# A change to a kernel

A Trainium2 kernel in raw Bass. Each change is traced through the code before it is run; then its result is given, and at the end why.

## The inputs

From the reference program:

~~~python
kernel_name = 'mk_flamingo_gated_d1_seqx_r4_e39b7e'
~~~

The reference program's inputs, by name, type and shape:

~~~text
x: float32 [8, 512, 256]
ctx_1024: float32 [8, 1601, 256]
g_xattn: float32 [1]
g_ffn: float32 [1]
L0_xattn_Wq: float32 [256, 256]
L0_xattn_Wk: float32 [256, 256]
L0_xattn_Wv: float32 [256, 256]
L0_xattn_Wo: float32 [256, 256]
L0_ffn_router_w: float32 [8, 256]
L0_ffn_w1: float32 [8, 256, 1024]
L0_ffn_w2: float32 [8, 1024, 256]
~~~

## The kernel

This version passes the check below. Parts that the changes do not touch are left out, as marked.

~~~python
from contextlib import ExitStack
import numpy as np
import concourse.bass as bass
from concourse import mybir
ALU = mybir.AluOpType
ACT = mybir.ActivationFunctionType
AX = mybir.AxisListType
F32 = mybir.dt.float32
BF16 = mybir.dt.bfloat16
I32 = mybir.dt.int32
U32 = mybir.dt.uint32
SP_ENGINE = mybir.EngineType.SP
DVE_ENGINE = mybir.EngineType.DVE
P = 128
B, N, D = 8, 512, 256
L = 1601
H = 16
DH = D // H
E, HID = 8, 1024
EPS = 1e-5
PLAN_STEPS = 18
KC = D // P
NT = N // P
LT = (L + P - 1) // P
GH = 4
G = H // GH
STEPS = G * LT
UNITS = 2 * STEPS
RING = 4
SLOTS = 3
# ... lines 31 to 34 left out
KCOLS = [(L * i) // KCHUNK for i in range(KCHUNK + 1)]
# ... lines 36 to 38 left out
TOKENS = B * N
ROW = D + 2
BLK = 128
REGION = TOKENS + BLK
SPARE = E * REGION
NBLK = (2 * TOKENS) // BLK + E - 1
HC = HID // P
# ... lines 46 to 58 left out
FIRST_BATCH_FILL_AT = {
# ... lines 60 to 77 left out
OUT = 9
STATS_X = (7, 11, 12, 13)
CENTRE_X = 17
class Iteration:
    def __init__(self, b, tail=True, cur=True, nxt=True):
        self.b, self.tail, self.cur, self.next = b, tail, cur, nxt
        has = {"tail": tail, "cur": cur, "next": nxt}
        self.ahead = nxt and not (b + 2 >= B)
        self.table = FIRST_BATCH_FILL_AT if b == 0 else FILL_AT
        order = [self.table[s] for s in sorted(self.table) if has[self.table[s][0]]]
        self.number = {(name, i): n for n, (_, name, i) in enumerate(order)}
# ... lines 89 to 95 stand in the diff
        kind, name, i = self.table[s]
        return (name, i) if {"tail": self.tail, "cur": self.cur, "next": self.next}[kind] else None
    def halves(self, s):
        now, after = self.fill(s), self.fill(s + 1)
# ... lines 100 to 105 left out
    def chunk(self, name, i):
        c = i if name == "q" else KC + i
        return c, ORDER.index(c), columns(name, i)
    def made(self, name, i):
        return self.base + self.number[(name, i)] + 1
def columns(name, i):
    return N if name == "q" else KCOLS[i % KCHUNK + 1] - KCOLS[i % KCHUNK]
def over_batches(eng, run):
    run(Iteration(0, tail=False))
# ... lines 115 to 121 stand in the diff
def wait_apart(eng, sem, value, passed):
    eng.wait_ge(sem, value)
    eng.sem_inc(passed, 1)
class Chain:
    def __init__(self, eng, sem, before):
        self.eng, self.sem, self.n, self.any = eng, sem, before, False
    def __call__(self, ins):
        self.n, self.any = self.n + 1, True
        ins.then_inc(self.sem, 1)
    def settle(self):
        if self.any:
            self.eng.wait_ge(self.sem, self.n)
# ... lines 134 to 138 left out
def attention_and_routing(nc, ctx, block, keep, x, ctx_t, g_xattn, g_ffn, wq_t, wk_t, wv_t, wo_t, router_t,
                          w1, w2, out, routed, q_parts_dram, k_parts_dram):
    ident, tri, ones, pad_row, plan = (keep[name] for name in ("ident", "tri", "ones", "pad_row", "plan"))
    w1_all, w2_all, pads_in, expert_in = (keep[name] for name in ("w1_all", "w2_all", "pads_in", "expert_in"))
    x_rows = x.rearrange("b (t p) c -> b p t c", p=P)
    out_rows = out[0:TOKENS, :].rearrange("(b t p) c -> b p t c", p=P, t=NT)
    ctx_rows = ctx_t.rearrange("b (k p) l -> b p k l", p=P)
    def sb(name, shape, dt=F32):
        return ctx.enter_context(nc.sbuf_tensor(name, shape, dt))
    def sem(name):
        return ctx.enter_context(nc.semaphore(name))
# ... lines 150 to 162 left out
    x_in, attn = (room[:, i, :].rearrange("p (t c) -> p t c", t=NT) for i in (0, 2))
    x_t, attn_t = (room[:, i, :].rearrange("p (k n) -> p k n", k=KC) for i in (1, 3))
    x2 = sb("x2", [P, NT, D])
    routed_rows = sb("routed_rows", [P, 2, NT, ROW])
    parts = sb("parts", [P, 2, 3, N], BF16)
    resid = sb("resid", [P, 2, N])
    o_acc = sb("o_acc", [P, N])
    row_t = sb("row_t", [P, KC, N])
    projections = sb("projections", [P, 4, KC, D])
    wq_sb, wk_sb, wv_sb, wo_sb = (projections[:, i, :, :] for i in range(4))
    router_sb = sb("router_sb", [P, KC, E])
    gx = sb("gx", [P, 1])
    gf = sb("gf", [P, 1])
    tgx = sb("tgx", [P, 1])
    tgf = sb("tgf", [P, 1])
# ... lines 178 to 180 left out
    rden = sb("rden", [P, NT, GH])
# ... lines 182 to 184 left out
    stats2 = sb("stats2", [P, NT, 6])
    mv2 = sb("mv2", [P, NT, 2])
    rstd2 = sb("rstd2", [P, 2, NT])
    minus_half = sb("minus_half", [P, NT])
    prob = sb("prob", [P, 3, NT, E])
    one_hot = sb("one_hot", [P, 2, NT, E])
    tmp = sb("tmp", [P, 2, NT, E])
    zero = sb("zero", [P, 1])
    top = sb("top", [P, 8, NT])
    chosen = sb("chosen", [P, NT, E])
    seen_at = sb("seen_at", [P, NT, E])
    slot = sb("slot", [P, NT, E])
    region_at = sb("region_at", [P, E])
    first_of = sb("first_of", [P, E])
    token = sb("token", [P, NT])
    place = sb("place", [P, 2, NT], U32)
    seen = sb("seen", [P, E])
# ... lines 202 to 209 left out
    past = sb("past", [P, NBLK, E])
    expert_f = sb("expert_f", [P, NBLK])
    first_f = sb("first_f", [P, NBLK])
# ... lines 213 to 218 stand in the diff
    def early_bank(n):
        return (*(scores[:, i, :] for i in range(2 * SLOTS)), spare[:, :], acc[:, :])[n % BANKS_EARLY]
    wq_in, wk_in, wv_in, wo_in = (sem(f"{w}_in") for w in ("wq", "wk", "wv", "wo"))
# ... lines 222 to 225 left out
    stack_in = [sem(f"stack_in_{g}") for g in range(G)]
    x_loaded = sem("x_loaded")
    ctx_loaded = sem("ctx_loaded")
    x2_loaded = sem("x2_loaded")
    scores_ready = sem("scores_ready")
    negmax_ready = sem("negmax_ready")
    exp_done = sem("exp_done")
    rz_ready = sem("rz_ready")
    vz_ready = sem("vz_ready")
    pv_done = sem("pv_done")
    acc_taken = sem("acc_taken")
    fill_ready = sem("fill_ready")
    fill_taken = sem("fill_taken")
# ... lines 239 to 247 left out
    parts_stored = [sem(f"parts_stored_{i}") for i in range(2)]
# ... lines 249 to 252 left out
    rden_ready = sem("rden_ready")
    stats2_done = sem("stats2_done")
    mv2_ready = sem("mv2_ready")
    rstd2_step = sem("rstd2_step")
    rows_ready = sem("rows_ready")
    logits_max = sem("logits_max")
    route_exp = sem("route_exp")
    route_step = sem("route_step")
    place_step = sem("place_step")
    rows_out = sem("rows_out")
    x2_stored = sem("x2_stored")
    centred1 = sem("centred1")
    centred2 = sem("centred2")
# ... lines 266 to 274 stand in the diff
    def load_w1(eng, e):
        eng.dma_start(w1_all[:, e * KC * HID:(e + 1) * KC * HID].rearrange("p (k h) -> p k h", k=KC),
                      w1[e].rearrange("(k p) h -> p k h", p=P)).then_inc(expert_in[e], 16)
    def load_q_block(eng, arrived, b, g, blk):
        eng.dma_start(q_stack[slice(blk, P, BLOCKS), g, :, :],
                      q_parts_dram[b % 2, Q_PART[blk], g * GH * DH:(g + 1) * GH * DH, :].rearrange(
                          "(h c) n -> c h n", c=DH)).then_inc(arrived[g], 16)
    def stacks_by(b, g):
        return b * LOADS - (16 * BLOCKS if b > 0 and g < len(early_q_in) else 0)
    def load_k_block(eng, b, g, blk):
        eng.dma_start(k_stack[slice(blk, P, BLOCKS), g, :, :],
                      k_parts_dram[b % 2, K_PART[blk], g * GH * DH:(g + 1) * GH * DH, :].rearrange(
                          "(h c) n -> c h n", c=DH)).then_inc(stack_in[g], 16)
# ... lines 288 to 294 left out
            m, i = i // KCHUNK, i % KCHUNK
            eng.dma_start(k_parts_dram[0, :, m * P:(m + 1) * P, KCOLS[i]:KCOLS[i + 1]].rearrange("s p n -> p s n"),
                          early_parts[:, at, :, 0:KCOLS[i + 1] - KCOLS[i]]).then_inc(early_stored[at], 16)
# ... lines 298 to 304 stand in the diff
            b = it.b
            sp.wait_ge(parts_ready, (b + 1) * CHUNKS + ORDER.index(c) + 1)
            if c < KC:
                sp.dma_start(q_parts_dram[(b + 1) % 2, :, c * P:(c + 1) * P, :].rearrange("s p n -> p s n"),
                             parts[:, c % 2, :, :]).then_inc(parts_stored[c % 2], 16)
            else:
                m, i = (c - KC) // KCHUNK, (c - KC) % KCHUNK
                n = KCOLS[i + 1] - KCOLS[i]
                sp.dma_start(k_parts_dram[(b + 1) % 2, :, m * P:(m + 1) * P, KCOLS[i]:KCOLS[i + 1]].rearrange("s p n -> p s n"),
                             parts[:, c % 2, :, 0:n]).then_inc(parts_stored[c % 2], 16)
# ... lines 315 to 324 left out
        def first():
            halfway = KCOLS[KCHUNK // 2]
            sp.dma_start(x_in[:, :, :], x_rows[0]).then_inc(x_loaded, 16)
            sp.dma_start(wk_sb[:, :, :], wk_t.rearrange("(k p) n -> p k n", p=P)).then_inc(wk_in, 16)
            for half, cols in enumerate((slice(0, halfway), slice(halfway, L))):
                sp.dma_start(ctx_sb[:, :, cols], ctx_rows[0][:, :, cols]).then_inc(early_ctx[half], 16)
            for w_sb, w, w_in in ((wv_sb, wv_t, wv_in), (wo_sb, wo_t, wo_in), (router_sb, router_t, wo_in)):
                sp.dma_start(w_sb[:, :, :], w.rearrange("(k p) n -> p k n", p=P)).then_inc(w_in, 16)
            for i in range(KCHUNK):
                store_early(sp, "k", i)
            stored_early(sp, *(("k", i) for i in range(KCHUNK)))
            for blk in range(BLOCKS):
                load_k_block(sp, 0, 0, blk)
            for i in range(KCHUNK, 2 * KCHUNK):
                store_early(sp, "k", i)
            store_early(sp, "q", 1)
            for blk in range(BLOCKS):
                load_k_block(sp, 0, 1, blk)
            sp.wait_ge(early_copied, KC)
            sp.dma_start(x_in[:, :, :], x_rows[1]).then_inc(x_loaded, 16)
            stored_early(sp, ("q", 1), *(("k", i) for i in range(KCHUNK, 2 * KCHUNK)))
            load_stacks(0, 2)
        def run(it):
# ... lines 348 to 365 left out
            if it.cur:
# ... lines 367 to 369 left out
                sp.dma_start(x2[:, :, :], x_rows[b]).then_inc(x2_loaded, 16)
            if it.ahead:
                load_x(it)
            if it.next:
                stores = CHUNKS // 2 * 16
                store_parts(it, 0)
                wait_apart(sp, parts_stored[0], (b + 1) * stores, passed_sp)
                wait_apart(sp, parts_stored[1], (b + 1) * stores - 16, passed_sp)
                sp.wait_ge(scores_ready, b * UNITS + 2 * LT)
                load_stacks(b + 1, 0)
                store_parts(it, 1)
                wait_apart(sp, parts_stored[1], (b + 1) * stores, passed_sp)
                for g in range(1, G - 1):
                    sp.wait_ge(scores_ready, b * UNITS + (g + 1) * 2 * LT)
# ... lines 384 to 396 stand in the diff
            at = nc.values_load(plan[0:1, e + 2 * NBLK:e + 2 * NBLK + 1], engines=[SP_ENGINE], min_val=0, max_val=SPARE)
            sp.dma_start(routed[bass.ds(at, BLK), :], pad_row[:, :]).then_inc(pads_in, 16)
        sp.wait_ge(x2_stored, B * 16)
    @block.tensor
    def _(pe):
        def turn_x(bank, i):
            for t in range(NT):
                mm = pe.transpose(bank[:, t * P:(t + 1) * P], x_in[:, t, i * P:(i + 1) * P], ident[:, :])
            return mm
        def project_q(bank, i, halves):
            for k in halves:
                mm = pe.matmul(bank[:, :], wq_sb[:, k, i * P:(i + 1) * P], x_t[:, k, :], start=(k == 0), stop=(k == KC - 1))
            return mm
        def project_k(bank, i, halves):
            m, c = i // KCHUNK, i % KCHUNK
            for k in halves:
                mm = pe.matmul(bank[:, 0:KCOLS[c + 1] - KCOLS[c]], wk_sb[:, k, m * P:(m + 1) * P],
                               ctx_sb[:, k, KCOLS[c]:KCOLS[c + 1]], start=(k == 0), stop=(k == KC - 1))
            return mm
        def project_v(bank, i, halves):
            for lt in (2 * i + h for h in halves if 2 * i + h < LT):
                r = rows_of(lt)
                for k in range(KC):
                    mm = pe.matmul(bank[0:r, (lt % 2) * D:(lt % 2 + 1) * D], ctx_sb[:, k, lt * P:lt * P + r],
                                   wv_sb[:, k, :], start=(k == 0), stop=(k == KC - 1))
            return mm
        def first():
# ... lines 424 to 426 left out
            for n, (name, i) in enumerate(EARLY):
# ... lines 428 to 447 left out
                if name == "k":
                    mm = project_k(bank, i, (0, 1))
                elif name == "q":
                    mm = project_q(bank, i, (0, 1))
# ... lines 452 to 456 left out
        def fill(it, name, i, halves):
# ... lines 458 to 493 left out
            elif name == "logits":
                for t in range(NT // 2, NT):
                    for k in range(KC):
                        mm = pe.matmul(spare[:, t * E:(t + 1) * E], row_t[:, k, t * P:(t + 1) * P],
                                       router_sb[:, k, :], start=(k == 0), stop=(k == KC - 1))
            else:
                pe.wait_ge(route_step, b * ROUTE_STEPS)
                pe.matmul(spare[:, 0:NT * E], tri[:, :], chosen[:, :, :], start=True, stop=False)
                mm = pe.matmul(spare[:, 0:NT * E], ones[:, :], seen_at[:, :, :], start=False, stop=True)
# ... lines 503 to 510 left out
        def unit_scores(b, s, p):
# ... lines 512 to 524 left out
            for j in (2 * p, 2 * p + 1):
                r = rows_of(lt)
                mm = pe.matmul(scores[0:r, 2 * (u % SLOTS) + j % 2, :], k_stack[:, g, j, lt * P:lt * P + r],
                               q_stack[:, g, j, :], start=True, stop=True)
            mm.then_inc(scores_ready, 1)
        def weigh(b, s):
            lt = s % LT
            r = rows_of(lt)
            pe.wait_ge(vz_ready, b * STEPS + s + 1)
            if lt == 0:
                wait(pe, acc_taken, b * G + s // LT)
            for j in range(GH):
                mm = pe.matmul(acc[32 * j:32 * j + 32, :], vz[0:r, s % RING, j, :], probs[0:r, s % RING, j, :],
                               start=(lt == 0), stop=(lt == LT - 1))
            mm.then_inc(pv_done, 1)
        def run(it):
            for s in range(STEPS):
                if it.cur:
                    unit_scores(it.b, s, 0)
                for f, halves in it.halves(s):
                    fill(it, *f, halves)
                if it.tail and s == LOGITS - 1:
                    first_logits(it)
                if it.cur:
                    unit_scores(it.b, s, 1)
                if s >= 2 and it.cur:
                    weigh(it.b, s - 2)
# ... lines 552 to 561 stand in the diff
            act.dma_start(wq_sb[:, :, :], wq_t.rearrange("(k p) n -> p k n", p=P)).then_inc(wq_in, 16)
            for g_sb, g_in in ((gx, g_xattn), (gf, g_ffn)):
                act.dma_start(g_sb[:, :], g_in.partition_broadcast(P)).then_inc(gates_in, 16)
            act.wait_ge(dve_setup, DVE_SETUP)
            act.wait_ge(gates_in, 32)
            act.activation(tgx[:, :], gx[:, :], ACT.Tanh).then_inc(tanh_ready, 1)
            act.activation(tgf[:, :], gf[:, :], ACT.Tanh).then_inc(tanh_ready, 1)
            for n, (name, i) in enumerate(EARLY):
                act.wait_ge(early_ready, n + 1)
                bank = early_bank(n)
                if name in ("q", "k"):
                    cols = columns(name, i)
                    act.activation(early_parts[:, EARLY_SPLIT.index((name, i)), 0, 0:cols], bank[:, 0:cols], ACT.Copy,
                                   scale=D ** -0.5 if name == "q" else 1.0).then_inc(high_ready, 1)
                elif name == "x_turn":
                    act.copy(x_t[:, i, :], bank[:, :]).then_inc(early_copied, 1)
                else:
                    act.copy(v_ones[:, 0, 2 * i:2 * i + 2, :, 0:DH],
                             bank[:, :].rearrange("p (t h c) -> p t h c", t=2, h=H)).then_inc(early_copied, 1)
        def take(it, name, i):
            b = it.b
            if name in ("q", "k"):
# ... lines 584 to 586 left out
                act.activation(parts[:, c % 2, 0, 0:n], spare[:, 0:n], ACT.Copy,
                               scale=D ** -0.5 if name == "q" else 1.0).then_inc(high_ready, 1)
            elif name in ("v", "own_v"):
                act.wait_ge(fill_ready, it.made(name, i))
                if (name, i) == ("v", 0) and b > 0:
                    act.wait_ge(vz_ready, b * STEPS)
                m = min(2, LT - 2 * i)
                r = rows_of(2 * i) if m == 1 else P
                act.copy(v_ones[0:r, (b + 1 if name == "v" else b) % 2, 2 * i:2 * i + m, :, 0:DH],
                         spare[0:r, 0:m * D].rearrange("p (t h c) -> p t h c", t=m, h=H)).then_inc(fill_taken, 1)
            elif name == "x_turn":
                act.wait_ge(fill_ready, it.made(name, i))
                act.copy(x_t[:, i, :], spare[:, :]).then_inc(fill_taken, 1)
# ... lines 600 to 618 stand in the diff
                        if s * GH * N < (at + 1) * EARLY_PART and at * EARLY_PART < (s + 1) * GH * N:
                            act.wait_ge(early_stored[at], 16)
                if s < STEPS - 1 and it.fill(s) and it.fill(s)[0] != "logits":
                    take(it, *it.fill(s))
                if s == LOGITS + 1 and it.tail:
                    take(it, "logits", 0)
                if not it.cur:
                    continue
                for p in range(2):
# ... lines 628 to 630 left out
                    act.wait_ge(negmax_ready, b * UNITS + u + 1)
                    if p == 0:
                        wait(act, pv_done, b * STEPS + s - RING + 1)
                    for j in (2 * p, 2 * p + 1):
                        e = act.activation(probs[0:r, s % RING, j, :], scores[0:r, 2 * (u % SLOTS) + j % 2, :],
                                           ACT.Exp, bias=negmax[0:r, u % 4, j % 2:j % 2 + 1],
                                           accum_out=z[0:r, s % RING, j:j + 1])
                    e.then_inc(exp_done, 1)
                if s == STEPS - 1 and it.fill(s):
# ... lines 640 to 645 stand in the diff
                            (zero[:, :], 0.0), (seen[:, :], 0.0), (ones_e[:, :], 1.0)):
            dve.memset(tile, value).then_inc(dve_setup, 1)
        for e in range(E):
            dve.memset(region_at[:, e:e + 1], float(e * REGION)).then_inc(dve_setup, 1)
            dve.memset(first_of[:, e:e + 1], float(E - e)).then_inc(dve_setup, 1)
        dve.wait_ge(dve_setup, DVE_SETUP)
        def bc(ap):
            return ap.unsqueeze(2).to_broadcast([P, NT, E])
        def pick(chain, k, values, free):
            chain(dve.tensor_reduce(top[:, k, :], values, AX.X, ALU.max))
            yield
            chain(dve.tensor_tensor(tmp[:, 0, :, :], values, bc(top[:, k, :]), ALU.is_equal))
            yield
            chain(dve.tensor_tensor(tmp[:, 0, :, :], tmp[:, 0, :, :],
                                    first_of[:, :].unsqueeze(1).to_broadcast([P, NT, E]), ALU.mult))
            yield
            chain(dve.tensor_reduce(top[:, free, :], tmp[:, 0, :, :], AX.X, ALU.max))
            yield
            chain(dve.tensor_tensor(one_hot[:, k, :, :], tmp[:, 0, :, :], bc(top[:, free, :]), ALU.is_equal))
            yield
        def first():
            dve.wait_ge(x_loaded, 16)
            for t in range(NT):
                dve.bn_stats(stats1[:, t, :], x_in[:, t, :]).then_inc(stats_done, 1)
            dve.wait_ge(stats_done, NT)
            for t in range(NT):
                dve.bn_aggr(mv1[:, t, :], stats1[:, t, :]).then_inc(mv_ready, 1)
            dve.wait_ge(rstd_step, 2)
            for t in range(NT):
                row = dve.tensor_scalar(x_in[:, t, :], x_in[:, t, :], mv1[:, t, 0:1], rstd1[:, 1, t:t + 1],
                                        ALU.subtract, ALU.mult)
                if t % 2:
                    row.then_inc(xn_ready, 1)
            for at, (name, i) in enumerate(EARLY_SPLIT):
                n = EARLY.index((name, i))
                cols = columns(name, i)
                high, middle, low = (early_parts[:, at, part, 0:cols] for part in range(3))
                dve.wait_ge(high_ready, at + 1)
                dve.scalar_tensor_tensor(out=resid[:, at % 2, 0:cols], in0=early_bank(n)[:, 0:cols],
                                         scalar=D ** -0.5 if name == "q" else 1.0, in1=high,
                                         op0=ALU.mult, op1=ALU.subtract).then_inc(early_split, 1)
                dve.wait_ge(early_split, at + 1)
                dve.tensor_copy(middle, resid[:, at % 2, 0:cols]).then_inc(middle_ready, 1)
                dve.wait_ge(middle_ready, at + 1)
                dve.tensor_tensor(low, resid[:, at % 2, 0:cols], middle, ALU.subtract).then_inc(parts_ready, 1)
# ... lines 691 to 772 left out
        def reciprocals(b, s):
            r = rows_of(s % LT)
            dve.wait_ge(exp_done, b * UNITS + 2 * s + 2)
            dve.reciprocal(rz[0:r, s % RING, :], z[0:r, s % RING, :]).then_inc(rz_ready, 1)
# ... lines 777 to 779 left out
        def run(it):
            b = it.b
            for s in range(STEPS):
                for p in range(2):
# ... lines 784 to 800 left out
                    if p == 1 and it.tail and s == OUT:
                        dve.wait_ge(fill_taken, it.made("out_proj", 1))
                    if p == 1 and it.tail and s in (OUT + 1, OUT + 2):
                        for t in range(2 * (s - OUT - 1), 2 * (s - OUT)):
                            dve.bn_stats(stats2[:, t, :], x2[:, t, :]).then_inc(stats2_done, 1)
                    if p == 1 and it.tail and s == OUT + 3:
# ... lines 807 to 820 stand in the diff
                            dve.wait_ge(x_loaded, (b + 2) * 16)
                        dve.bn_stats(stats1[:, t, :], x_in[:, t, :]).then_inc(stats_done, 1)
                    if p == 1 and it.next and s == CENTRE_X - 1:
                        wait_apart(dve, stats_done, (b + 2) * NT, passed_dve)
                        for t in range(NT):
                            dve.bn_aggr(mv1[:, t, :], stats1[:, t, :]).then_inc(mv_ready, 1)
                    if it.tail and s == ROUTE and p == 0:
                        routing = Chain(dve, route_step, (b - 1) * ROUTE_STEPS)
                        route_steps = route(b, routing)
                    if it.tail and ROUTE <= s < ROUTE + (ROUTE_STEPS + 1) // 2:
                        in_turn(routing, route_steps)
                    if it.tail and s == PLACE and p == 0:
                        routing.settle()
                        placing = Chain(dve, place_step, (b - 1) * PLACE_STEPS)
                        place_steps = place_rows(it, placing)
                    if it.tail and PLACE <= s < PLACE + PLACE_STEPS // 2:
# ... lines 837 to 843 stand in the diff
            steps.settle()
        dve.wait_ge(counted, 1)
        chain(dve.tensor_copy(count[:, :], acc[:, 0:E]))
        chain(dve.tensor_tensor(pad_at[:, :], count[:, :], region_at[:, :], ALU.add))
        dve.tensor_copy(plan[:, 2 * NBLK:2 * NBLK + E], pad_at[:, :]).then_inc(pads_known, 1)
        chain(dve.tensor_scalar(count_up[:, :], count[:, :], float(BLK - 1), None, ALU.add))
        chain(dve.tensor_scalar(blocks_i[:, :], count_up[:, :], BLK.bit_length() - 1, None, ALU.logical_shift_right))
        chain(dve.tensor_copy(blocks_of[:, :], blocks_i[:, :]))
        chain(dve.tensor_tensor_scan(last_of[:, :], ones_e[:, :], blocks_of[:, :], 0.0, ALU.mult, ALU.add))
# ... lines 853 to 868 left out
    def _(pool):
# ... lines 870 to 895 left out
        def first():
            pool.wait_ge(mv_ready, NT)
            one_over_deviation(mv1, rstd1, rstd_step, 0)
            store_early(pool, "q", 0)
            stored_early(pool, ("q", 0))
            for blk in range(BLOCKS):
                load_q_block(pool, early_q_in, 0, 0, blk)
            for blk in range(BLOCKS):
                load_q_block(pool, early_q_in, 0, 1, blk)
            pool.dma_start(out[TOKENS:TOKENS + P, :], pad_row[:, 0:D]).then_inc(rows_out, 16)
            pool.wait_ge(early_copied, len(EARLY_COPIED))
        def weigh_values(b, s):
            g, lt = s // LT, s % LT
            r = rows_of(lt)
            pool.wait_ge(rz_ready, b * STEPS + s + 1)
            wait(pool, pv_done, b * STEPS + s - RING + 1)
            pool.tensor_tensor(vz[0:r, s % RING, :, 0:DH + 1], v_ones[0:r, b % 2, lt, g * GH:(g + 1) * GH, :],
                               rz[0:r, s % RING, :].unsqueeze(2).to_broadcast([r, GH, DH + 1]),
# ... lines 914 to 920 stand in the diff
                if it.cur and s >= 1:
                    if s <= LT and ("own_v", (s - 1) // 2) in it.number:
                        pool.wait_ge(fill_taken, it.made("own_v", (s - 1) // 2))
                    weigh_values(b, s - 1)
                if it.tail and s == 0:
                    weigh_values(b - 1, STEPS - 1)
                if it.tail and s == OUT + 4:
# ... lines 928 to 943 stand in the diff
                    wait_apart(pool, mv_ready, (b + 2) * NT, passed_pool)
                    one_over_deviation(mv1, rstd1, rstd_step, (b + 1) * 2)
                if it.next and s in (CENTRE_X, CENTRE_X + 1):
                    by_row(ALU.subtract, x_in, x_in, mv1[:, :, 0], s - CENTRE_X).then_inc(centred1, 1)
                if it.next and s in (CENTRE_X + 2, CENTRE_X + 3):
                    pool.wait_ge(centred1, 2 * (b + 1))
                    by_row(ALU.mult, x_in, x_in, rstd1[:, 1, :], s - CENTRE_X - 2).then_inc(xn_ready, 1)
# ... lines 951 to 958 left out
                if f and f[0] in ("q", "k"):
                    name, i = f
                    c, at, n = it.chunk(name, i)
                    pool.wait_ge(fill_taken, it.made(name, i))
                    pool.tensor_tensor(parts[:, c % 2, 1, 0:n], resid[:, at % 2, 0:n], zero[:, 0:1].to_broadcast([P, n]),
                                       ALU.add).then_inc(middle_ready, 1)
                if it.tail and STEPS - 2 * NT <= s:
                    k, t = (s - STEPS + 2 * NT) // NT, (s - STEPS + 2 * NT) % NT
                    if s == STEPS - 2 * NT:
                        pool.wait_ge(rows1_ready, 2 * b)
                        wait_apart(pool, place_step, b * PLACE_STEPS, passed_pool)
                    pool.indirect_dma_start(
# ... lines 971 to 977 stand in the diff
    MIDDLE = NBLK - 5
    BANKS = HC * BLK // 512
    HB = HC // BANKS
    assert MIDDLE % 2 == 0 and BLK == P
    def sb(name, shape, dt=F32):
        return ctx.enter_context(nc.sbuf_tensor(name, shape, dt))
    def sem(name):
        return ctx.enter_context(nc.semaphore(name))
# ... lines 986 to 1006 left out
    passed_pool, passed_dve = (sem(f"passed_in_experts_{e}") for e in ("pool", "dve"))
# ... lines 1008 to 1016 left out
    def _(sp):
# ... lines 1018 to 1032 left out
    def _(pe):
        def turn(j, slot):
            pe.wait_ge(rows_in[slot], (j // 2 + 1) * 16)
            wait(pe, rows_taken, j)
            for k in range(KC):
                mm = pe.transpose(ps_rows[:, k * BLK:(k + 1) * BLK], rows[:, slot, k * P:(k + 1) * P], ident[:, :])
            mm.then_inc(turned, 1)
        def first(j, slot):
            pe.wait_ge(rows_taken, j + 1)
            pe.wait_ge(w1_ready, j + 1)
            wait(pe, gelu_done, (j - 1) * BANKS)
            for h in range(HC):
                for k in range(KC):
                    mm = pe.matmul(ps_hidden[:, slot * BANKS + h // HB, (h % HB) * BLK:(h % HB + 1) * BLK],
                                   w1_sb[:, slot, k * HID + h * P:k * HID + (h + 1) * P],
                                   rows_t[:, slot, k * BLK:(k + 1) * BLK], start=(k == 0), stop=(k == KC - 1))
                if h % HB == HB - 1:
                    mm.then_inc(hidden_ready, 1)
        def second(j, slot):
            pe.wait_ge(w2_ready, j + 1)
            wait(pe, scaled, j - 1)
            for h in range(HC):
                if h % HB == 0:
                    pe.wait_ge(gelu_done, j * BANKS + h // HB + 1)
                mm = pe.matmul(ps_y[:, slot, 0:D], hidden[:, slot, h * BLK:(h + 1) * BLK],
                               w2_sb[:, slot, h * D:(h + 1) * D], start=(h == 0), stop=(h == HC - 1))
            mm.then_inc(y_ready, 1)
        def run(j, slot, last):
            first(j, slot)
# ... lines 1062 to 1069 stand in the diff
        over_blocks(pe, run)
        second(NBLK - 1, (NBLK - 1) % 2)
    @block.scalar
    def _(act):
        def run(j, slot, last):
            for q in range(BANKS):
                act.wait_ge(hidden_ready, j * BANKS + q + 1)
                if q == 0:
                    wait(act, y_ready, j - 1)
                act.activation(hidden[:, slot, q * 512:(q + 1) * 512], ps_hidden[:, slot * BANKS + q, :],
                               ACT.Gelu).then_inc(gelu_done, 1)
# ... lines 1081 to 1083 left out
    def _(dve):
# ... lines 1085 to 1107 left out
        def run(j, slot, last):
            if not last:
                e = expert(j + 1)
                take_w1(j + 1, 1 - slot, e)
            take_gates(j, slot)
            if not last:
                take_rows(j + 1, 1 - slot)
            scale(j - 1, 1 - slot)
            if not last:
                take_w2(j + 1, 1 - slot, e)
# ... lines 1118 to 1146 left out
    routed = nc.dram_tensor("routed", (SPARE + BLK, ROW), F32, kind="Internal").ap()
# ... lines 1148 to 1150 left out
        keep = {name: ctx.enter_context(nc.sbuf_tensor(name, [P, n], dt))
                for name, n, dt in (("ident", P, F32), ("tri", P, F32), ("ones", P, F32), ("pad_row", ROW, F32),
                                    ("plan", 3 * NBLK, I32), ("w1_all", E * KC * HID, F32),
                                    ("w2_all", E * HC * D, F32))}
        for name in ("built", "pads_in"):
            keep[name] = ctx.enter_context(nc.semaphore(name))
        keep["expert_in"] = [ctx.enter_context(nc.semaphore(f"expert_in_{e}")) for e in range(E)]
# ... lines 1158 to 1188 left out
~~~

## The check

Each version is built for the chip and then run in the instruction-level simulator with its race detector on. The run must end, and the outputs must be finite and agree with the reference within bounds. A version can fail by a data race, a semaphore race, a deadlock, NaN or inf, wrong values, a read of memory that it has not written, or a refusal by the build. The simulator fills memory that was never written with NaN and refuses most reads of bytes that still belong to an earlier tile. The race detector takes semaphore waits and drains, with what follows from them, as order. Queue order serves between TensorE's matmuls and transposes, except in the row-tile case below; on another engine it does not order a compute instruction's write after an earlier compute instruction's read, whatever the distance. It also counts as data races, when nothing orders them, two engines on one PSUM bank and 32-partition quadrant, reads included; two matmuls from different row tiles of one tiling mode into one bank and quadrant; and two Pool instructions in which different Q7 cores both read or both write the same 16 partitions, the cores being counted from each operand's start partition. A wait on an engine's compute instruction covers its earlier compute instructions. Most reads of SBUF or PSUM bytes last written under another tensor's name are refused, padding included.

## Change 1, to the kernel above

~~~diff
--- before.py
+++ after.py
@@ -89,7 +89,7 @@
         self.fills = len(order)
         full = len(FILL_AT)
         ahead = sum(1 for kind, _, _ in FILL_AT.values() if kind == "next")
-        self.base = 0 if b == 0 else len(FIRST_BATCH_FILL_AT) + (b - 1) * full - (ahead if b == B else 0)
+        self.base = 0 if b == 0 else len(FIRST_BATCH_FILL_AT) + (b - 1) * full
     def fill(self, s):
         if s not in self.table:
             return None
@@ -115,7 +115,6 @@
     for b in range(1, B - 1):
         run(Iteration(b))
     run(Iteration(B - 1, nxt=False))
-    run(Iteration(B, cur=False, nxt=False))
 def wait(eng, sem, value):
     if not (isinstance(value, int) and value <= 0):
         eng.wait_ge(sem, value)
@@ -213,6 +212,8 @@
     row_f = sb("row_f", [P, NBLK])
     early_parts = under(w2_all, 0, [CHUNKS, 3, N], BF16)
     EARLY_PART = 3 * N // 2
+    half_tiles = [range(2 * half, 2 * half + 2) for half in range(2)]
+    half_cols = [slice(half * N // 2, (half + 1) * N // 2) for half in range(2)]
     scores = ctx.enter_context(nc.psum_tensor("scores", [P, 2 * SLOTS, N], F32))
     acc = ctx.enter_context(nc.psum_tensor("acc", [P, N], F32))
     spare = ctx.enter_context(nc.psum_tensor("spare", [P, N], F32))
@@ -266,9 +267,24 @@
     rows1_ready = sem("rows1_ready")
     counted = sem("counted")
     plan_step = sem("plan_step")
+    last_o_turned = sem("last_o_turned")
+    last_attn_ready = sem("last_attn_ready")
+    last_attn_turned = sem("last_attn_turned")
+    last_attn_copied = sem("last_attn_copied")
+    last_projected = sem("last_projected")
+    last_x2_ready = sem("last_x2_ready")
+    last_rows_turned = sem("last_rows_turned")
+    last_row_t_by_act = sem("last_row_t_by_act")
+    last_row_t_by_dve = sem("last_row_t_by_dve")
+    last_logits_ready = sem("last_logits_ready")
+    last_logits_shifted = sem("last_logits_shifted")
+    last_route_step = sem("last_route_step")
+    last_chosen = sem("last_chosen")
+    last_prefixed = sem("last_prefixed")
+    last_placed = sem("last_placed")
     pads_known = sem("pads_known")
     keep.update(room=room, projections=projections, q_stack=q_stack, parts=parts, row_t=row_t, scores=scores, spare=spare,
-                plan_step=plan_step, rows_out=rows_out, x2_stored=x2_stored, fill_taken=fill_taken, parts_stored=parts_stored)
+                plan_step=plan_step, rows_out=rows_out, x2_stored=x2_stored, last_placed=last_placed)
     passed_sp, passed_dve, passed_pool = (sem(f"passed_{e}") for e in ("sp", "dve", "pool"))
     ROUTE_STEPS, PLACE_STEPS = 25, 6
     DVE_SETUP = 6 + 2 * E
@@ -298,7 +314,6 @@
     def stored_early(eng, *pieces):
         for piece in pieces:
             eng.wait_ge(early_stored[EARLY_SPLIT.index(piece)], 16)
-    EARLY_W1 = (G - 1) * (GH * L // 2) // (KC * HID)
     @block.sync
     def _(sp):
         def store_parts(it, c):
@@ -384,13 +399,21 @@
                     load_stacks(b + 1, g)
             if it.ahead:
                 load_ctx(it)
-            if b == B - 1:
-                for e in range(EARLY_W1):
-                    groups = -(-(e + 1) * KC * HID // (GH * L // 2))
-                    sp.wait_ge(scores_ready, b * UNITS + groups * 2 * LT)
-                    load_w1(sp, e)
-        first()
+        def last():
+            b = B - 1
+            for e in range(E):
+                groups = min(G, -(-(e + 1) * KC * HID // (GH * L // 2)))
+                sp.wait_ge(scores_ready, b * UNITS + groups * 2 * LT)
+                load_w1(sp, e)
+            sp.wait_ge(vz_ready, B * STEPS)
+            sp.wait_ge(pv_done, B * STEPS)
+            for e in range(E):
+                sp.dma_start(w2_all[:, e * HC * D:(e + 1) * HC * D].rearrange("p (k c) -> p k c", k=HC),
+                             w2[e].rearrange("(k p) c -> p k c", p=P)).then_inc(expert_in[e], 16)
+            sp.wait_ge(last_x2_ready, NT)
+            sp.dma_start(out_rows[b], x2[:, :, :]).then_inc(x2_stored, 16)
         over_batches(sp, run)
+        last()
         sp.dma_start(routed[SPARE:SPARE + BLK, :], pad_row[:, :]).then_inc(pads_in, 16)
         sp.wait_ge(pads_known, 1)
         for e in range(E):
@@ -552,10 +575,63 @@
                 if s < 2 and it.tail:
                     weigh(it.b - 1, STEPS + s - 2)
         first()
+        def last():
+            b = B - 1
+            fills = Iteration(b, nxt=False)
+            def project(t, k):
+                return pe.matmul(scores[:, 2 + (t + 2) % NT, 0:D], attn_t[:, k, t * P:(t + 1) * P], wo_sb[:, k, :],
+                                 start=(k == 0), stop=(k == KC - 1))
+            weigh(b, STEPS - 2)
+            pe.wait_ge(fill_taken, fills.base + fills.fills)
+            pe.wait_ge(exp_done, B * UNITS - 2)
+            for t in half_tiles[0]:
+                project(t, 0)
+            weigh(b, STEPS - 1)
+            pe.wait_ge(exp_done, B * UNITS)
+            for t in half_tiles[1]:
+                project(t, 0)
+            for half in range(2):
+                pe.wait_ge(acc_taken, B * G + half)
+                for t in half_tiles[half]:
+                    mm = pe.transpose(scores[:, half, t * P:(t + 1) * P], o_acc[:, t * P:(t + 1) * P], ident[:, :])
+                mm.then_inc(last_o_turned, 1)
+            for half in range(2):
+                pe.wait_ge(last_attn_ready, half + 1)
+                for t in half_tiles[half]:
+                    mm = pe.transpose(scores[:, half, t * P:(t + 1) * P], attn[:, t, P:2 * P], ident[:, :])
+                mm.then_inc(last_attn_turned, 1)
+            for half in range(2):
+                pe.wait_ge(last_attn_copied, half + 1)
+                for t in half_tiles[half]:
+                    project(t, 1).then_inc(last_projected, 1)
+            for half in range(2):
+                pe.wait_ge(rows_ready, 2 * b + half + 1)
+                for k in range(KC):
+                    for t in half_tiles[half]:
+                        mm = pe.transpose(scores[:, 2 * half + k, t * P:(t + 1) * P], routed_rows[:, 0, t, k * P:(k + 1) * P], ident[:, :])
+                    mm.then_inc(last_rows_turned, 1)
+            for half in range(2):
+                pe.wait_ge(last_row_t_by_act, 2 + half)
+                if half == 1:
+                    pe.wait_ge(last_row_t_by_dve, 1)
+                for t in half_tiles[half]:
+                    for k in range(KC):
+                        mm = pe.matmul(spare[:, t * E:(t + 1) * E], row_t[:, k, t * P:(t + 1) * P],
+                                       router_sb[:, k, :], start=(k == 0), stop=(k == KC - 1))
+            mm.then_inc(last_logits_ready, 1)
+            pe.wait_ge(last_chosen, 1)
+            pe.matmul(spare[:, 0:NT * E], tri[:, :], chosen[:, :, :], start=True, stop=False)
+            pe.matmul(spare[:, 0:NT * E], ones[:, :], seen[:, :].unsqueeze(1).to_broadcast([P, NT, E]), start=False, stop=False)
+            for t in range(NT - 1):
+                mm = pe.matmul(spare[:, (t + 1) * E:NT * E], ones[:, :],
+                               chosen[:, t, :].unsqueeze(1).to_broadcast([P, NT - 1 - t, E]), start=False, stop=(t == NT - 2))
+            mm.then_inc(last_prefixed, 1)
+            pe.matmul(acc[:, 0:E], ones[:, :], seen[:, :], start=True, stop=False)
+            for t in range(NT):
+                mm = pe.matmul(acc[:, 0:E], ones[:, :], chosen[:, t, :], start=False, stop=(t == NT - 1))
+            mm.then_inc(counted, 1)
         over_batches(pe, run)
-        pe.wait_ge(acc_taken, B * G)
-        pe.wait_ge(route_step, B * ROUTE_STEPS)
-        pe.matmul(acc[:, 0:E], ones[:, :], seen[:, :], start=True, stop=True).then_inc(counted, 1)
+        last()
     @block.scalar
     def _(act):
         def first():
@@ -600,19 +676,17 @@
             elif name == "logits":
                 act.wait_ge(fill_taken, it.made("logits", 0))
                 act.activation(prob[:, 1, :, :], prob[:, 0, :, :], ACT.Exp).then_inc(route_exp, 1)
-        def load_experts():
-            act.wait_ge(scores_ready, B * UNITS)
-            act.wait_ge(vz_ready, B * STEPS)
-            act.wait_ge(pv_done, B * STEPS)
-            for e in range(E):
-                if e >= EARLY_W1:
-                    load_w1(act, e)
-                act.dma_start(w2_all[:, e * HC * D:(e + 1) * HC * D].rearrange("p (k c) -> p k c", k=HC),
-                              w2[e].rearrange("(k p) c -> p k c", p=P)).then_inc(expert_in[e], 16)
+        def last():
+            for half in range(2):
+                act.wait_ge(last_attn_turned, half + 1)
+                act.copy(attn_t[:, 1, half_cols[half]], scores[:, half, half_cols[half]]).then_inc(last_attn_copied, 1)
+            for half, k in ((0, 0), (0, 1), (1, 0)):
+                act.wait_ge(last_rows_turned, 2 * half + k + 1)
+                act.copy(row_t[:, k, half_cols[half]], scores[:, 2 * half + k, half_cols[half]]).then_inc(last_row_t_by_act, 1)
+            act.wait_ge(last_logits_shifted, 1)
+            act.activation(prob[:, 1, :, :], prob[:, 0, :, :], ACT.Exp).then_inc(route_exp, 1)
         def run(it):
             b = it.b
-            if b == B:
-                load_experts()
             for s in range(STEPS):
                 if b == 0 and s < RING:
                     for at in range(CHUNKS):
@@ -640,6 +714,7 @@
                     take(it, *it.fill(s))
         first()
         over_batches(act, run)
+        last()
     @block.vector
     def _(dve):
         for tile, value in ((v_ones[:, :, :, :, DH], 1.0), (vz[:, :, :, :], 0.0), (minus_half[:, :], -0.5),
@@ -807,14 +882,6 @@
                         wait_apart(dve, stats2_done, b * NT, passed_dve)
                         for t in range(NT):
                             dve.bn_aggr(mv2[:, t, :], stats2[:, t, :]).then_inc(mv2_ready, 1)
-                    if p == 1 and b == B and s == OUT + 4:
-                        wait_apart(dve, rstd2_step, b * 2, passed_dve)
-                        dve.wait_ge(rows_out, (b - 1) * 2 * NT * 16 + 16)
-                        for t in range(NT):
-                            row = dve.tensor_scalar(routed_rows[:, 0, t, 0:D], x2[:, t, :], mv2[:, t, 0:1], rstd2[:, 1, t:t + 1],
-                                                    ALU.subtract, ALU.mult)
-                            if t % 2:
-                                row.then_inc(rows_ready, 1)
                     if p == 0 and it.next and s in STATS_X:
                         t = STATS_X.index(s)
                         if t == 0:
@@ -837,7 +904,77 @@
                         in_turn(placing, place_steps)
         first()
         dve.wait_ge(constants, 1)
+        def last():
+            b = B - 1
+            reciprocals(b, STEPS - 1)
+            dve.wait_ge(pv_done, B * STEPS)
+            for cols in half_cols:
+                dve.tensor_copy(o_acc[:, cols], acc[:, cols]).then_inc(acc_taken, 1)
+            for half in range(2):
+                turned_o = scores[:, half, :].rearrange("p (t j c) -> p t j c", t=NT, j=GH)
+                tiles = slice(2 * half, 2 * half + 2)
+                dve.wait_ge(last_o_turned, half + 1)
+                dve.reciprocal(rden[:, tiles, :], turned_o[:, tiles, :, DH]).then_inc(rden_ready, 1)
+                dve.wait_ge(rden_ready, B * G + half)
+                dve.tensor_tensor(attn[:, tiles, (G - 1) * GH * DH:].rearrange("p t (j c) -> p t j c", j=GH),
+                                  turned_o[:, tiles, :, 0:DH], rden[:, tiles, :].unsqueeze(3).to_broadcast([P, 2, GH, DH]),
+                                  ALU.mult).then_inc(last_attn_ready, 1)
+            dve.wait_ge(x2_loaded, B * 16)
+            for half in range(2):
+                for t in half_tiles[half]:
+                    dve.wait_ge(last_projected, t + 1)
+                    dve.scalar_tensor_tensor(out=x2[:, t, :], in0=scores[:, 2 + (t + 2) % NT, 0:D], scalar=tgx[:, 0:1],
+                                             in1=x2[:, t, :], op0=ALU.mult, op1=ALU.add).then_inc(last_x2_ready, 1)
+                for t in half_tiles[half]:
+                    dve.wait_ge(last_x2_ready, t + 1)
+                    dve.bn_stats(stats2[:, t, :], x2[:, t, :]).then_inc(stats2_done, 1)
+                for t in half_tiles[half]:
+                    dve.wait_ge(stats2_done, b * NT + t + 1)
+                    dve.bn_aggr(mv2[:, t, :], stats2[:, t, :]).then_inc(mv2_ready, 1)
+            dve.wait_ge(rows_out, b * 2 * NT * 16 + 16)
+            for half in range(2):
+                dve.wait_ge(rstd2_step, 2 * (b + half + 1))
+                for t in half_tiles[half]:
+                    row = dve.tensor_scalar(routed_rows[:, 0, t, 0:D], x2[:, t, :], mv2[:, t, 0:1], rstd2[:, 1, t:t + 1],
+                                            ALU.subtract, ALU.mult)
+                row.then_inc(rows_ready, 1)
+            dve.wait_ge(last_rows_turned, 4)
+            dve.tensor_copy(row_t[:, 1, half_cols[1]], scores[:, 3, half_cols[1]]).then_inc(last_row_t_by_dve, 1)
+            logits = spare[:, 0:NT * E].rearrange("p (t e) -> p t e", t=NT)
+            dve.wait_ge(last_logits_ready, 1)
+            dve.tensor_reduce(top[:, 7, :], logits, AX.X, ALU.max).then_inc(logits_max, 1)
+            dve.wait_ge(logits_max, B)
+            dve.tensor_tensor(prob[:, 0, :, :], logits, bc(top[:, 7, :]), ALU.subtract).then_inc(last_logits_shifted, 1)
+            routing = Chain(dve, last_route_step, 0)
+            def chain(ins):
+                routing(ins)
+                routing.settle()
+            dve.wait_ge(route_exp, B)
+            chain(dve.tensor_reduce(top[:, 6, :], prob[:, 1, :, :], AX.X, ALU.add))
+            chain(dve.reciprocal(top[:, 7, :], top[:, 6, :]))
+            chain(dve.tensor_tensor(prob[:, 0, :, :], prob[:, 1, :, :], bc(top[:, 7, :]), ALU.mult))
+            for _ in pick(chain, 0, prob[:, 0, :, :], 2):
+                pass
+            chain(dve.scalar_tensor_tensor(out=prob[:, 2, :, :], in0=one_hot[:, 0, :, :], scalar=-2.0, in1=prob[:, 0, :, :],
+                                           op0=ALU.mult, op1=ALU.add))
+            for _ in pick(chain, 1, prob[:, 2, :, :], 3):
+                pass
+            dve.tensor_tensor(chosen[:, :, :], one_hot[:, 0, :, :], one_hot[:, 1, :, :], ALU.add).then_inc(last_chosen, 1)
+            chain(dve.tensor_tensor(top[:, 6, :], top[:, 0, :], top[:, 1, :], ALU.add))
+            chain(dve.reciprocal(top[:, 7, :], top[:, 6, :]))
+            chain(dve.tensor_scalar(top[:, 7, :], top[:, 7, :], tgf[:, 0:1], None, ALU.mult))
+            chain(dve.tensor_tensor(routed_rows[:, :, :, D], top[:, 0:2, :],
+                                    top[:, 7, :].unsqueeze(1).to_broadcast([P, 2, NT]), ALU.mult))
+            chain(dve.tensor_copy(routed_rows[:, :, :, D + 1].bitcast(U32),
+                                  token[:, :].unsqueeze(1).to_broadcast([P, 2, NT])))
+            dve.wait_ge(last_prefixed, 1)
+            chain(dve.tensor_tensor(slot[:, :, :], logits, region_at[:, :].unsqueeze(1).to_broadcast([P, NT, E]), ALU.add))
+            chain(dve.tensor_tensor(tmp[:, :, :, :], slot[:, :, :].unsqueeze(1).to_broadcast([P, 2, NT, E]),
+                                    one_hot[:, :, :, :], ALU.mult))
+            chain(dve.tensor_reduce(top[:, 6:8, :], tmp[:, :, :, :], AX.X, ALU.add))
+            dve.tensor_copy(place[:, :, :], top[:, 6:8, :]).then_inc(last_placed, 1)
         over_batches(dve, run)
+        last()
         steps = Chain(dve, plan_step, 0)
         def chain(ins):
             steps(ins)
@@ -914,7 +1051,6 @@
                                ALU.mult).then_inc(vz_ready, 1)
         def run(it):
             b = it.b
-            last = b == B
             for s in range(STEPS):
                 if s == 0 and it.cur and b > 0:
                     pool.wait_ge(fill_taken, it.base)
@@ -928,16 +1064,12 @@
                     wait_apart(pool, mv2_ready, b * NT, passed_pool)
                     one_over_deviation(mv2, rstd2, rstd2_step, (b - 1) * 2)
                     pool.wait_ge(rows_out, (b - 1) * 2 * NT * 16 + 16)
-                if it.tail and not last and s in (OUT + 4, OUT + 5):
+                if it.tail and s in (OUT + 4, OUT + 5):
                     by_row(ALU.subtract, routed_rows[:, 1, :, :], x2, mv2[:, :, 0], s - OUT - 4).then_inc(centred2, 1)
-                if it.tail and not last and s in (OUT + 5, OUT + 6):
+                if it.tail and s in (OUT + 5, OUT + 6):
                     pool.wait_ge(centred2, 2 * b)
                     by_row(ALU.mult, routed_rows[:, 0, :, :], routed_rows[:, 1, :, :], rstd2[:, 1, :], s - OUT - 5).then_inc(rows_ready, 1)
-                if last and s in (OUT + 6, OUT + 7):
-                    half = slice(2 * (s - OUT - 6), 2 * (s - OUT - 5))
-                    pool.wait_ge(rows_ready, 2 * (b - 1) + s - OUT - 5)
-                    pool.tensor_copy(routed_rows[:, 1, half, 0:D], routed_rows[:, 0, half, 0:D]).then_inc(rows1_ready, 1)
-                if it.tail and not last and s in (OUT + 6, OUT + 7):
+                if it.tail and s in (OUT + 6, OUT + 7):
                     pool.wait_ge(rows_ready, 2 * b)
                     by_row(ALU.mult, routed_rows[:, 1, :, :], routed_rows[:, 1, :, :], rstd2[:, 1, :], s - OUT - 6).then_inc(rows1_ready, 1)
                 if it.next and s == CENTRE_X:
@@ -971,7 +1103,28 @@
                         out=routed, out_offset=bass.IndirectOffsetOnAxis(place[:, k, t:t + 1], 0),
                         in_=routed_rows[:, k, t, :], in_offset=None).then_inc(rows_out, 16)
         first()
+        def last():
+            b = B - 1
+            weigh_values(b, STEPS - 1)
+            for half in range(2):
+                tiles = slice(2 * half, 2 * half + 2)
+                pool.wait_ge(mv2_ready, b * NT + 2 * (half + 1))
+                pool.tensor_scalar(rstd2[:, 0, tiles], mv2[:, tiles, 1], EPS, None, ALU.add).then_inc(rstd2_step, 1)
+                pool.wait_ge(rstd2_step, 2 * (b + half) + 1)
+                pool.tensor_tensor(rstd2[:, 1, tiles], rstd2[:, 0, tiles], minus_half[:, tiles], ALU.pow).then_inc(rstd2_step, 1)
+            for half in range(2):
+                tiles = slice(2 * half, 2 * half + 2)
+                pool.wait_ge(rows_ready, 2 * b + half + 1)
+                pool.tensor_copy(routed_rows[:, 1, tiles, 0:D], routed_rows[:, 0, tiles, 0:D]).then_inc(rows1_ready, 1)
+            pool.wait_ge(rows1_ready, 2 * B)
+            pool.wait_ge(last_placed, 1)
+            for k in range(2):
+                for t in range(NT):
+                    pool.indirect_dma_start(
+                        out=routed, out_offset=bass.IndirectOffsetOnAxis(place[:, k, t:t + 1], 0),
+                        in_=routed_rows[:, k, t, :], in_offset=None).then_inc(rows_out, 16)
         over_batches(pool, run)
+        last()
 def experts(nc, ctx, block, keep, routed, out):
     ident, plan, w1_all, w2_all = (keep[name] for name in ("ident", "plan", "w1_all", "w2_all"))
     pads_in, expert_in = keep["pads_in"], keep["expert_in"]
@@ -1062,8 +1215,7 @@
             if not last:
                 turn(j + 1, 1 - slot)
             second(j - 1, 1 - slot)
-        last = Iteration(B, cur=False, nxt=False)
-        pe.wait_ge(keep["fill_taken"], last.base + last.fills)
+        pe.wait_ge(keep["last_placed"], 1)
         turn(0, 0)
         first(0, 0)
         turn(1, 1)
~~~

### Trace

1. The hunks, in order.
- `self.base`: the `ahead` correction for b == B goes.
- `over_batches`: the drain iteration `Iteration(B, cur=False, nxt=False)` goes.
- `half_tiles`, `half_cols`: (0,1)/(2,3) and columns 0:256/256:512.
- Fifteen `last_*` semaphores; `keep` loses `fill_taken`, `parts_stored` and gains `last_placed`.
- SP: `EARLY_W1` goes; `last()` loads all w1 and w2 and stores x2 of batch 7.
- PE `last()`: final weighs, projection, transposes, logits, prefix, `counted`.
- ACT `last()`: copies and Exp, in place of `load_experts`.
- DVE `last()`: reciprocals, acc copy, attn, x2, stats, routing, place.
- Pool `last()`: vz, rstd2, row copy, scatter; `last = b == B` goes.
- Experts PE waits on `last_placed`.

2. Base. Does any surviving iteration need the correction? It applied only at b == 8, which is no longer built by `over_batches`. PE waits on `fills.base + fills.fills` with `Iteration(7, nxt=False)`: base plus full minus ahead, which is exactly the old base of iteration 8. Consistent.

3. Units and banks on PE. STEPS = 4*13 = 52, UNITS = 104. The last units are u = 101 (101%3 = 2, banks 4,5), 102 (banks 0,1), 103 (banks 2,3). `project` puts t = 0,1,2,3 in banks 4,5,2,3. `exp_done >= B*UNITS-2` covers units through 101, so banks 4,5 are free; `exp_done >= B*UNITS` frees 2,3 and 0,1. Exp follows the DVE maximum through `negmax_ready`. Closed.

4. Does an accumulation group lose its bits? `project(t, 0)` has `start=True` and is alone in its bank; `project(t, 1)` comes later with `start=False`. Between them, transposes go to banks 0 and 1 and `weigh` to acc. The Trainium skill (PSUM) says that `first_mm` clears only the bank containing the output, so the partial sums stand.

5. Weighs. `run` at batch 7 reaches `weigh(7, 49)`; `last` adds 50 and 51. Weigh 51 needs vz_ready 416, from Pool's `weigh_values(b, STEPS - 1)`, which needs `rz_ready` from DVE's `reciprocals(b, STEPS - 1)`, which needs `exp_done` 832. ACT produces that without waiting on any `last` work. No cycle.

6. acc and o_acc. DVE waits `pv_done` 416 and copies two halves, so `acc_taken` goes from 31 to 32 and 33; PE waits `B * G + half` = 32, 33. The previous o_acc reader on PE precedes weigh 51, which `pv_done` covers. PE next writes acc for `counted`, much later.

7. Banks 0 and 1. Turned o goes to bank `half`; DVE reads it and increments `last_attn_ready`; PE waits `half + 1` before the attn transpose into that bank. ACT then copies it out and increments `last_attn_copied`, awaited in turn. Rows of half 0 overwrite banks 0,1 after both copies; rows of half 1 overwrite banks 2,3 after DVE has produced x2[2], x2[3] from them, through `rows_ready`. No two engines share a bank unordered.

8. Does `rden` have a write after an earlier DVE read? Group 2's consumption lies behind `fill_taken`, awaited by PE before `last_o_turned`. Waits are 32 and 33 on `rden_ready`, if it counts one per group before; that increment is left out. The first read of attn columns 0:192 depends on fills that are likewise left out, but the full `fill_taken` wait stands behind them.

9. Statistics. x2: each t waits `last_projected` t+1, then bn_stats waits `last_x2_ready`, then bn_aggr waits `stats2_done` 28+t+1. Pool waits `mv2_ready` 30 then 32. `rstd2_step` starts at 14: Pool makes 15, waits 15, makes 16, then 17, waits 17, makes 18; DVE waits 16 and 18. The old Pool reads of rstd2 lie behind its `rows1_ready, 2 * b` wait. DVE overwriting mv2 lies behind Pool's subtract through `rows_ready`, the row fills and `fill_taken`. Closed.

10. routed_rows. DVE waits `rows_out >= 7*128+16 = 912`, all scatters of batches 0 to 6 plus the out pad. It then raises `rows_ready` 14 to 15, 16; PE and Pool wait 15, 16. Pool's copy raises `rows1_ready` to 16 and waits 16. DVE's later writes touch columns D and D+1, Pool's columns 0:D. The scatter waits `last_placed`, after those on DVE.

11. row_t. `last_rows_turned` counts (0,0),(0,1),(1,0),(1,1) as 1 to 4. ACT takes 1,2,3 from banks 0,1,2; DVE takes 4 from bank 3. PE waits act 2, then act 3 and DVE 1. All four quarters are written before their logits.

12. Routing. Each `chain` settles, so same-engine reads after writes and the reuse of `top`, `tmp` and `prob` are ordered. `logits_max` and `route_exp` wait for B = 8: seven tails plus one. Chosen is read on PE after `last_chosen`, which also follows DVE's reads of the logits in spare. The step counts agree with the old constants: 20 routing steps and 5 for running counts give 25; two row columns and four placing steps give 6.

13. Prefix values. Spare gets tri·chosen, plus ones·seen for every tile, plus ones·chosen[t] on columns (t+1)*8:32, for t = 0,1,2. Tile 3 thus gets chosen[0..2]. `counted` sums seen and all four chosen, where the old form used an updated seen. Only the first matmul of each group has start. Broadcast operands have zero steps in the free dimension and match 32, 24, 16, 8 columns.

14. Expert loads. groups for e = 0..7: 1,2,2,3,4,4,4,4. Experts 6 and 7 reach words 12288 to 16384, past k_stack's 12808. What lies there? The allocation is left out. The old loads of e ≥ 4 also waited on vz and pv. An overlay of ctx_sb (3202 words) would fit, and its PE readers precede the final `scores_ready`; nothing printed shows a later reader there. w2 keeps both waits, which cover probs, vz and v_ones; the printed Exp/early_parts test puts probs there.

15. Experts. PE's `last_placed` covers DVE's final spare read, and the earlier chain covers scores. DVE's plan follows `counted`, after PE's last reads of row_t, attn_t and weights. Could a left-out line still use `keep["parts_stored"]` or Pool's old `last`? No printed line does.

16. Weighing. The riskiest accesses are the w1 loads for experts 6 and 7, closed only by `scores_ready` as far as the overlay can be inferred, and the reuse of scores banks, closed by the `exp_done`, `last_attn_ready` and `last_attn_copied` waits. No printed line yields a race, a cycle or a wrong value. The forecast is a pass, with residual doubt about the unseen overlay and unseen names.

Verdict before the run: it passes the check (chance of passing: 76 in 100).

### Result

The version deadlocked.

~~~text
DeadlockException: Deadlock detected!
simulate(): machine quiescent with 31 timeline(s) still parked — deadlock:
  core 0 I-1005: parked on SemWait { wait: SyncWait { sync_type: semaphore, id: 111, ant_name: Some("wk_in"), wait_mode: sem_ge_imm, wait_value: Some(16), wait_reg: None }, receive_overhead_ns: 12 }
  core 0 I-10186: parked on SemWait { wait: SyncWait { sync_type: semaphore, id: 122, ant_name: Some("x_loaded"), wait_mode: sem_ge_imm, wait_value: Some(16), wait_reg: None }, receive_overhead_ns: 7 }
  core 0 I-14050: parked on SemWait { wait: SyncWait { sync_type: semaphore, id: 157, ant_name: Some("mv_ready"), wait_mode: sem_ge_imm, wait_value: Some(4), wait_reg: None }, receive_overhead_ns: 35 }
[cut]
~~~

## Trying a fix

The message, which is cut, shows `wk_in` parked at 16, `x_loaded` at 16 and `mv_ready` at 4. SP's `first()` issues the initial `x_in` and `wk_sb` loads that raise the first two. The hunk that put `last()` into SP also removed the call `first()` before `over_batches(sp, run)`; the function stays defined but is never called. DVE's `first()` therefore stops at `dve.wait_ge(x_loaded, 16)` and never reaches `bn_stats` and `bn_aggr`, so Pool's `pool.wait_ge(mv_ready, NT)`, with NT = 4, starves. The `wk_in` wait is left out, likely PE's. The repair must run those loads ahead of batch 0, so the call belongs before `over_batches(sp, run)`. PE, ACT, DVE and Pool still call their own `first()`.

~~~diff
--- before.py
+++ after.py
@@ -413,4 +413,5 @@
             sp.wait_ge(last_x2_ready, NT)
             sp.dma_start(out_rows[b], x2[:, :, :]).then_inc(x2_stored, 16)
+        first()
         over_batches(sp, run)
         last()
~~~

The restored call issues the loads behind `x_loaded` and `wk_in`; DVE then makes the four `mv_ready` increments for Pool. It adds no semaphore or storage and restores the old order at the start of SP. The remaining risk is a fault in the new `last()` functions, which the early deadlock hid: expert weights over left-out overlays, or counts on left-out lines. The printed counts for batch 7 agree, so a pass is likely. Chance of passing: 90 in 100.

The patched version passed the check.

The pass confirms that the missing call was the fault and that no further one failed the check. It leaves unproven what no run tested alone, each hunk of the `last()` functions among it; the patched version was not run on a chip. The patch cures the fault, restores the issue order that SP's start had before, adds no wait beyond those that `first()` had, and gives up no other part of the change. The printed code shows no second place to mend.

## Why change 1 failed

The rule comes from the code: a wait never passes when the increments that it lacks are never issued or themselves stand behind it. Before the change, the call ahead of `over_batches(sp, run)` protected these waits. SP's `run` did not take its place. For batch 0 it calls `load_x(it)`, whose body is left out, but the message shows the first wait on `x_loaded` still parked when the machine stood still. Its printed store of parts waits on `parts_ready`, which DVE raises only after the wait that starves.

A chip would hang too (not run). The Trainium skill's page on debugging hangs lists an unsatisfiable set of semaphore waits among the usual causes.

The trace in hindsight. Step 1 went wrong. Its SP line reads "`EARLY_W1` goes; `last()` loads all w1 and w2 and stores x2 of batch 7", and it omits the removed `first()`. No later step visited SP's start.

Comparing the call lines would have shown the fault: the PE, ACT, DVE and Pool hunks keep `first()` as context and add `last()` after `over_batches`, while SP's shows `-        first()`. Following the first 16 of `x_loaded` back to a printed increment then leads to a function without a caller.

Step 16's "No printed line yields a race, a cycle or a wrong value" therefore overlooks the hang, and its forecast of a pass is false.

The overlay doubt of steps 14 and 16 was not the fault: the patched version keeps those w1 loads and passes.

To carry over. When a change rewrites per-engine prologue and epilogue calls, list for each engine which calls remain. For every removed call, find the semaphores it raised and check that each wait that remains on them is still met by issued instructions that do not stand behind that wait.
